# A change to a kernel

A Trainium2 kernel in raw Bass. Each change is traced through the code before it is run; then its result is given, and at the end why.

## The inputs

From the reference program:

~~~python
kernel_name = 'mk_macaron_d1_jaxref_r8_1ba0fc'
_drawn_inputs = setup_inputs
def setup_inputs(seed: int=0):
    np.random.seed(seed)
    _w = jnp.asarray
    def _L0_attn_setup():
        import jax, jax.numpy as jnp
        import numpy as np
        DIM = 128
        HEADS = 16
        DIM_HEAD = 64
        INNER = HEADS * DIM_HEAD
        EPS = 1e-10
        def safe_softmax(s):
            m = jnp.max(s, axis=-1, keepdims=True)
            e = jnp.exp(s - m)
            return e / (jnp.sum(e, axis=-1, keepdims=True) + EPS)
        key = jax.random.key(seed)
        ks = jax.random.split(key, 6)
        B, N = (4, 256)
        x = jax.random.normal(ks[0], (B, N, DIM), dtype=jnp.float32)
        s_in = 1.0 / np.sqrt(DIM)
        s_inner = 1.0 / np.sqrt(INNER)
        Wq = jax.random.uniform(ks[1], (INNER, DIM), jnp.float32, -s_in, s_in)
        Wk = jax.random.uniform(ks[2], (INNER, DIM), jnp.float32, -s_in, s_in)
        Wv = jax.random.uniform(ks[3], (INNER, DIM), jnp.float32, -s_in, s_in)
        Wo = jax.random.uniform(ks[4], (DIM, INNER), jnp.float32, -s_inner, s_inner)
        bo = jax.random.uniform(ks[5], (DIM,), jnp.float32, -s_inner, s_inner)
        return {'x': x, 'Wq': Wq, 'Wk': Wk, 'Wv': Wv, 'Wo': Wo, 'bo': bo}
    _L0_attn_in = _L0_attn_setup()
    def _L0_ffn_setup():
        import jax, jax.numpy as jnp
        import numpy as np
        TOP_K = 8
        key = jax.random.key(seed)
        k0, k1, k2, k3, k4 = jax.random.split(key, 5)
        B, S, D, E, F = (4, 256, 128, 64, 96)
        scale = 0.02
        return {'hidden_states': jax.random.normal(k0, (B, S, D), dtype=jnp.float32), 'gate_w': jax.random.normal(k1, (E, D), dtype=jnp.float32) * scale, 'gate_proj': jax.random.normal(k2, (E, D, F), dtype=jnp.float32) * scale, 'up_proj': jax.random.normal(k3, (E, D, F), dtype=jnp.float32) * scale, 'down_proj': jax.random.normal(k4, (E, F, D), dtype=jnp.float32) * scale}
    _L0_ffn_in = _L0_ffn_setup()
    _d = {'L0_attn_x': _L0_attn_in['x'], 'L0_attn_Wq': _L0_attn_in['Wq'], 'L0_attn_Wk': _L0_attn_in['Wk'], 'L0_attn_Wv': _L0_attn_in['Wv'], 'L0_attn_Wo': _L0_attn_in['Wo'], 'L0_attn_bo': _L0_attn_in['bo'], 'L0_ffn_gate_w': _L0_ffn_in['gate_w'], 'L0_ffn_gate_proj': _L0_ffn_in['gate_proj'], 'L0_ffn_up_proj': _L0_ffn_in['up_proj'], 'L0_ffn_down_proj': _L0_ffn_in['down_proj']}
    _x0 = _d['L0_attn_x']
    _d['L0_attn_x'] = jax.random.normal(jax.random.fold_in(jax.random.key(seed), 1), (16, 256, 128), dtype=_x0.dtype)
    del _x0
    return _d
def setup_inputs(seed=0):
    import zlib
    import numpy as np
    out = dict(_drawn_inputs(seed))
    spreads = {}
    factors = {'L0_attn_Wq': 4.633,
     'L0_attn_Wk': 4.598,
     'L0_attn_bo': 2.804,
     'L0_ffn_gate_w': 8.0,
     'L0_ffn_gate_proj': 8.0,
     'L0_ffn_up_proj': 8.0,
     'L0_ffn_down_proj': 8.0}
    for name, (base, spread) in spreads.items():
        noise = np.random.default_rng([zlib.crc32(name.encode()), seed]).standard_normal(out[name].shape)
        drawn = base * np.exp(spread * noise) if base else spread * noise
        out[name] = jnp.asarray(drawn.astype(out[name].dtype))
    for name, factor in factors.items():
        out[name] = (out[name] * factor).astype(out[name].dtype)
    return out
~~~

## The kernel

This version passes the check below. Parts that the changes do not touch are left out, as marked.

~~~python
import concourse.bass as bass
from concourse import mybir
from contextlib import ExitStack
FP32 = mybir.dt.float32
FP32R = mybir.dt.float32r
ALU = mybir.AluOpType
ACT = mybir.ActivationFunctionType
AX = mybir.AxisListType
P = 128
D = 128
BATCH, SEQ = 16, 256
E, F, TOP_K = 64, 96, 8
HEADS, DH = 16, 64
INNER = HEADS * DH
LN_EPS, SOFTMAX_EPS = 1e-5, 1e-10
TILES = BATCH * SEQ // P
BT = 4
NB = BT * P
BLOCKS = TILES // BT
GE = 4
GROUPS = E // GE
FS = P // GE
CPG = F // FS
CHUNKS = GROUPS * CPG
GW = CPG * P
UNROLL = 2
GPL = 2
LAG = 3
PAIR_CHUNKS = UNROLL * CHUNKS
STATS_AT, NORM_AT, TURN_AT, SPLIT_AT, LOGIT_AT, SHIFT_AT = 3, 6, 9, 11, 14, 17
EXP_AT, PROB_AT, TOP_AT, PICK_AT, WEIGHT_AT, WTURN_AT, WCOPY_AT = 19, 22, 25, 28, 31, 34, 36
PAIRS = HEADS // 2
def macaron_block(nc, x, wq, wk, wv, wo, bo, gate_w, gate_proj, up_proj, down_proj, out):
    x_v = x.rearrange("b (p s) d -> p b (s d)", s=2)
    out_v = out.rearrange("b (p s) d -> p b (s d)", s=2)
    ctx = ExitStack()
    with ctx:
        def sb(name, shape, dt=FP32, scope=ctx):
            return scope.enter_context(nc.sbuf_tensor(name, shape, dt))
        def sem(name):
            return ctx.enter_context(nc.semaphore(name))
        def weight_parts(name, scope=ctx):
            hi = sb(f"{name}_hi", [P, GROUPS, GW], FP32R, scope)
            with nc.sbuf_tensor(f"{name}_raw", [P, GROUPS, GW], FP32) as raw:
                pass
            return raw, hi, sb(f"{name}_lo", [P, GROUPS, GW], FP32R, scope)
        gate_raw, gate_hi, gate_lo = weight_parts("gate")
        up_raw, up_hi, up_lo = weight_parts("up")
        xs = sb("xs", [P, TILES + BT, D])
        spread = sb("spread", [P, GROUPS, P], FP32R)
        ident = sb("ident", [P, P])
        rw = sb("rw", [P, E])
        rw_hi = sb("rw_hi", [P, E], FP32R)
        rw_lo = sb("rw_lo", [P, E], FP32R)
        bias_row = sb("bias_row", [1, D])
        ones_row = sb("ones_row", [1, P])
        stats = sb("stats", [P, BT, 6])
        mean_var = sb("mean_var", [P, BT, 2])
        var_eps = sb("var_eps", [P, BT])
        rstd = sb("rstd", [P, BT])
        neg_half = sb("neg_half", [P, BT])
        spare = sb("spare", [P, 1])
        with ExitStack() as ffn_scope:
            def fb(name, shape, dt=FP32):
                return sb(name, shape, dt, ffn_scope)
            down_raw, down_hi, down_lo = weight_parts("down", ffn_scope)
            act_buf = fb("act_buf", [P, 3, NB])
            h_hi = fb("h_hi", [P, LAG, NB], FP32R)
            h_lo = fb("h_lo", [P, LAG, NB], FP32R)
            xnT_hi = fb("xnT_hi", [P, 2, NB], FP32R)
# ... lines 71 to 78 left out
        with ExitStack() as attn_scope:
            def ab(name, shape, dt=FP32):
                return sb(name, shape, dt, attn_scope)
            wq_s = ab("wq_s", [P, INNER])
            wk_s = ab("wk_s", [P, INNER])
            wv_s = ab("wv_s", [P, INNER])
            wo_s = ab("wo_s", [P, PAIRS, D])
            qkT = ab("qkT", [P, PAIRS, 2, SEQ])
            v_s = ab("v_s", [P, 2, INNER])
            prob = ab("prob", [P, 8, 2, SEQ])
            probT = ab("probT", [P, 4, 2, SEQ])
            ctxT = ab("ctxT", [P, PAIRS, SEQ])
            a_rows = ab("a_rows", [P, 2, D])
            a_xnT = ab("a_xnT", [P, SEQ])
            neg_max = ab("neg_max", [P, HEADS, 2])
            row_sum = ab("row_sum", [P, HEADS, 2])
            row_inv = ab("row_inv", [P, HEADS, 2])
        bank = [ctx.enter_context(nc.psum_tensor(f"bank{i}", [P, 512], FP32)) for i in range(8)]
        consts = sem("consts")
# ... lines 98 to 101 left out
        def feed_forward(block, ph, loads):
            def s(name):
                return sem(f"{name}{ph}")
            NW = len(loads)
            WAYS = [[s(f"weight_in{g}_{m}_") for m in range(NW)] for g in range(GROUPS // GPL)]
# ... lines 107 to 109 left out
            xn_turned, xnT_ready = s("xn_turned"), s("xnT_ready")
            logits_done, shifted, exp_done = s("logits_done"), s("shifted"), s("exp_done")
            weights_ready, weights_turned, wT_ready = s("weights_ready"), s("weights_turned"), s("wT_ready")
            spread_done, gate_done, up_done = s("spread_done"), s("gate_done"), s("up_done")
            silu_done, scaled, h_done = s("silu_done"), s("scaled"), s("h_done")
            hi_done, lo_done, down_done = s("hi_done"), s("lo_done"), s("down_done")
            yT_done, y_turned, x_added = s("yT_done"), s("y_turned"), s("x_added")
            gate_ps, up_ps, w_ps = bank[0:2], bank[2:5], bank[5]
            y_ps, aux = bank[6], bank[7]
            SPLITS = [(g, m) for g in range(GROUPS) for m in range(NW)]
            EARLY = 2 * NW
            def splits_at(c):
                return [n for n in range(EARLY, len(SPLITS)) if (n - EARLY) * CPG // NW == c]
            def split_count(g, m):
                return SPLITS.index((g, m)) + 1
# ... lines 125 to 128 left out
            def positions():
                for c in range(PAIR_CHUNKS + LAG):
                    yield c, c // CHUNKS, c % CHUNKS
            @block.sync
            def _(sp):
                if ph == 0:
                    sp.dma_start(xs[:, 0:BT, :].rearrange("p (b s) d -> p b (s d)", s=2), x_v[:, 0:2, :]).then_inc(x_in, 16)
                for g in range(GROUPS // GPL):
                    for m, (view, raw, _hi, _lo) in enumerate(loads):
                        some = slice(g * GPL, (g + 1) * GPL)
                        sp.dma_start(raw[:, some, :], view[:, some, :]).then_inc(WAYS[g][m], 16)
                if ph == 1:
                    with sp.Fori(0, BLOCKS) as i:
                        sp.wait_ge(x_added, i + 1)
                        sp.dma_start(out_v[:, bass.ds(2 * i, 2), :],
                                     xs[:, bass.ds(BT * i, BT), :].rearrange("p (b s) d -> p b (s d)", s=2)).then_inc(x_out, 16)
                    sp.wait_ge(x_out, 16 * BLOCKS)
            @block.gpsimd
            def _(pool):
                if ph == 0:
                    nc.gpsimd.memset(ident[:, :], 0.0).then_inc(consts, 1)
                    nc.gpsimd.memset(spread[:, :, :].bitcast(FP32), 0.0).then_inc(consts, 1)
                    nc.gpsimd.memset(neg_half[:, :], -0.5).then_inc(consts, 1)
                    nc.gpsimd.memset(xs[:, TILES:TILES + BT, :], 0.0).then_inc(consts, 1)
                    pool.wait_ge(consts, 4)
                    nc.gpsimd.affine_select(out=ident[:, :], in_=ident[:, :], compare_op=ALU.not_equal, fill=1.0,
                                            base=0, pattern=[[-1, P]], channel_multiplier=1).then_inc(consts, 1)
                    wide = spread[:, :, :].rearrange("p g (i k) -> p (g i) k", k=FS)
                    nc.gpsimd.affine_select(out=wide, in_=wide.bitcast(FP32), compare_op=ALU.not_equal, fill=1.0,
                                            base=0, pattern=[[-1, E], [0, FS]], channel_multiplier=1).then_inc(consts, 1)
                    pool.wait_ge(consts, 6)
                    nc.gpsimd.affine_select(out=wide, in_=wide.bitcast(FP32), compare_op=ALU.not_equal, fill=1.0,
                                            base=-E, pattern=[[-1, E], [0, FS]], channel_multiplier=1).then_inc(consts, 1)
                def rstd_of(count):
                    pool.wait_ge(var_ready, count)
                    nc.gpsimd.tensor_tensor(rstd[:, :], var_eps[:, :], neg_half[:, :], ALU.pow).then_inc(rstd_ready, 1)
                rstd_of(1)
                def body(i, first):
                    for c, blk, k in positions():
                        if c < PAIR_CHUNKS and k == STATS_AT:
                            rstd_of(i * UNROLL + blk + 2)
                        if c < PAIR_CHUNKS:
                            pool.wait_ge(hi_done, i * PAIR_CHUNKS + c + 1)
                            if c >= LAG:
                                pool.wait_ge(down_done, i * PAIR_CHUNKS + c - LAG + 1)
                            nc.gpsimd.tensor_tensor(h_lo[:, c % LAG, :], act_buf[:, c % 3, :], h_hi[:, c % LAG, :].bitcast(FP32),
                                                    ALU.subtract).then_inc(lo_done, 1)
                over_pairs(pool, body)
# ... lines 177 to 195 left out
                def body(i, first):
                    for c, blk, k in positions():
                        if c < PAIR_CHUNKS:
                            act.wait_ge(gate_done, i * PAIR_CHUNKS + c + 1)
                            if c >= 3:
                                act.wait_ge(lo_done, i * PAIR_CHUNKS + c - 2)
                            nc.scalar.activation(act_buf[:, c % 3, :], gate_ps[c % 2][:, :], ACT.Silu).then_inc(silu_done, 1)
                        if 1 <= c <= PAIR_CHUNKS:
                            act.wait_ge(h_done, i * PAIR_CHUNKS + c)
                            if c - 1 >= LAG:
                                act.wait_ge(down_done, i * PAIR_CHUNKS + c - LAG)
                            nc.scalar.activation(h_hi[:, (c - 1) % LAG, :], act_buf[:, (c - 1) % 3, :], ACT.Copy).then_inc(hi_done, 1)
                        if first:
                            for n in splits_at(c):
                                high_part(n)
                        if c == CHUNKS + LAG:
                            take_yT(i * PAIR_CHUNKS + CHUNKS)
                        if c < PAIR_CHUNKS and k == EXP_AT:
                            exp_of(i * UNROLL + blk + 2)
                    take_yT(i * PAIR_CHUNKS + PAIR_CHUNKS)
                over_pairs(act, body)
            @block.tensor
            def _(pe):
# ... lines 219 to 222 left out
                def turn_rows(ready, count, done):
                    pe.wait_ge(ready, count)
                    for t in range(BT):
                        last = nc.tensor.transpose(aux[:, t * P:(t + 1) * P], rows[:, t, :], ident[:, :])
                    last.then_inc(done, 1)
# ... lines 228 to 237 left out
                    for t in range(BT):
                        last = nc.tensor.transpose(aux[:, t * P:(t + 1) * P], yT[:, t * P:(t + 1) * P], ident[:, :])
                    last.then_inc(y_turned, 1)
                pe.wait_ge(consts, 7)
                pe.wait_ge(rw_split, 2)
                turn_rows(xn_ready, 1, xn_turned)
                logits(1, 0)
                turn_rows(weights_ready, 2, weights_turned)
                def split_weights(first, blk, g, m):
                    if first and blk == 0 and (g, m) in SPLITS:
                        pe.wait_ge(weight_lo, split_count(g, m))
                def body(i, first):
                    for c, blk, k in positions():
                        if c < PAIR_CHUNKS:
# ... lines 252 to 296 left out
            def _(dve):
                if ph == 0:
                    dve.wait_ge(small_in, 16)
                    nc.vector.tensor_copy(rw_hi[:, :], rw[:, :]).then_inc(rw_split, 1)
                    dve.wait_ge(rw_split, 1)
                    nc.vector.tensor_tensor(rw_lo[:, :], rw[:, :], rw_hi[:, :].bitcast(FP32), ALU.subtract).then_inc(rw_split, 1)
                    dve.wait_ge(x_in, 32)
                    dve.wait_ge(consts, 7)
                CHAIN = 2 + 5 + 7
                def over_experts(a):
                    return a.unsqueeze(2).broadcast_to([P, BT, E])
# ... lines 308 to 369 left out
                STAGES = (STATS_AT, NORM_AT, SPLIT_AT, SHIFT_AT, PROB_AT, TOP_AT, PICK_AT, WEIGHT_AT, WCOPY_AT)
# ... lines 371 to 384 left out
                def body(i, first):
                    for c, blk, k in positions():
                        if c < PAIR_CHUNKS:
                            at = i * PAIR_CHUNKS + c + 1
                            G = c // CPG
# ... lines 390 to 405 left out
                    add_y(i * UNROLL + 2, (i * UNROLL + 1) * BT)
                over_pairs(dve, body)
        def attention(block):
            weights_in, q_scaled = sem("attn_weights_in"), sem("q_scaled")
            chain, var_ready, rstd_ready, xn_ready = sem("a_chain"), sem("a_var_ready"), sem("a_rstd_ready"), sem("a_xn_ready")
            xn_turned, xnT_ready, unit_done = sem("a_xn_turned"), sem("a_xnT_ready"), sem("unit_done")
            unit_taken = sem("unit_taken")
            scores_done, max_done, exp_done, sum_ready, inv_ready, scaled = (
                sem("scores_done"), sem("max_done"), sem("a_exp_done"), sem("sum_ready"), sem("inv_ready"), sem("a_scaled"))
            prob_turned, probT_ready, context_done, ctxT_ready = (sem("prob_turned"), sem("probT_ready"),
                                                                  sem("context_done"), sem("ctxT_ready"))
            out_done, added = sem("out_done"), sem("a_added")
            turn_ps, unit_ps, ctx_ps, out_ps = bank[4:8]
            UNITS = ([("qk", p) for p in range(6)] + [("v", (0, 0)), ("qk", 6), ("v", (1, 0)), ("qk", 7),
                                                       ("v", (0, 1)), ("v", (1, 1))])
            NU = len(UNITS)
            AHEAD = 4
            EXP_AHEAD = 3
            SCALED_AHEAD = 2
            def score_ps(h):
                return bank[h % 4]
            def later(b, h):
                return (b, h) if h < HEADS else (b + 1, h - HEADS)
            @block.sync
            def _(sp):
                for a, b in ((wq_s[:, :], wq), (wk_s[:, :], wk), (wv_s[:, :], wv), (wo_s[:, :, :], wo)):
                    sp.dma_start(a, b).then_inc(weights_in, 16)
                sp.dma_start(bias_row[:, :], bo).then_inc(weights_in, 16)
            @block.gpsimd
            def _(pool):
                nc.gpsimd.memset(ones_row[:, :], 1.0).then_inc(q_scaled, 1)
                pool.wait_ge(weights_in, 16 * 5)
                nc.gpsimd.tensor_scalar(wq_s[:, :], wq_s[:, :], DH ** -0.5, None, ALU.mult).then_inc(q_scaled, 1)
                def rstd_of(n):
                    pool.wait_ge(var_ready, n + 1)
                    nc.gpsimd.tensor_tensor(rstd[:, 0:2], var_eps[:, 0:2], neg_half[:, 0:2], ALU.pow).then_inc(rstd_ready, 1)
                rstd_of(0)
                rstd_of(1)
                with pool.Fori(0, BATCH) as b:
                    rstd_of(b + 2)
            @block.tensor
            def _(pe):
                def turn_xn(n, first):
                    pe.wait_ge(xn_ready, n + 1)
                    if not first:
                        pe.wait_ge(unit_taken, n * NU)
                    for s in range(2):
                        last = nc.tensor.transpose(unit_ps[:, s * P:(s + 1) * P], a_rows[:, s, :], ident[:, :])
                    last.then_inc(xn_turned, 1)
                def unit(n, u):
                    what, w = UNITS[u]
                    if u == 0:
                        pe.wait_ge(xnT_ready, n + 1)
                    else:
                        pe.wait_ge(unit_taken, n * NU + u)
                    if what == "v":
                        s, half = w
                        last = nc.tensor.matmul(unit_ps[:, :], a_xnT[:, s * P:(s + 1) * P],
                                                wv_s[:, half * 512:(half + 1) * 512], start=True, stop=True)
                    else:
                        for m, weights in enumerate((wq_s, wk_s)):
                            last = nc.tensor.matmul(unit_ps[:, m * SEQ:(m + 1) * SEQ], weights[:, w * P:(w + 1) * P],
                                                    a_xnT[:, :], start=True, stop=True)
                    last.then_inc(unit_done, 1)
                def scores(n, p, first=False):
                    pe.wait_ge(unit_taken, n * NU + UNITS.index(("qk", p)) + 1)
                    if not first:
                        pe.wait_ge(exp_done, n * HEADS + 2 * p - 2)
                    for qt in range(2):
                        for hh in range(2):
                            r = DH * hh
                            last = nc.tensor.matmul(score_ps(2 * p + hh)[:, qt * SEQ:(qt + 1) * SEQ],
                                                    qkT[r:r + DH, p, 0, qt * P:(qt + 1) * P], qkT[r:r + DH, p, 1, :],
                                                    start=True, stop=True)
                    last.then_inc(scores_done, 1)
                def turn(b, h):
                    pe.wait_ge(scaled, b * HEADS + h + 1)
                    if h >= 1:
                        pe.wait_ge(probT_ready, b * HEADS + h)
                    for kt in range(2):
                        for qt in range(2):
                            last = nc.tensor.transpose(turn_ps[:, kt * SEQ + qt * P:kt * SEQ + (qt + 1) * P],
                                                       prob[:, h % 8, qt, kt * P:(kt + 1) * P], ident[:, :])
                    last.then_inc(prob_turned, 1)
                def context(b, p):
                    pe.wait_ge(probT_ready, b * HEADS + 2 * p + 2)
                    if p >= 1:
                        pe.wait_ge(ctxT_ready, b * PAIRS + p)
                    for kt in range(2):
                        for hh in range(2):
                            r, h = DH * hh, 2 * p + hh
                            last = nc.tensor.matmul(ctx_ps[r:r + DH, 0:SEQ], v_s[:, kt, h * DH:(h + 1) * DH],
                                                    probT[:, h % 4, kt, :], start=(kt == 0), stop=(kt == 1))
                    last.then_inc(context_done, 1)
                def project(b, s):
                    here = out_ps[:, s * D:(s + 1) * D]
                    for p in range(PAIRS):
                        nc.tensor.matmul(here, ctxT[:, p, s * P:(s + 1) * P], wo_s[:, p, :], start=(p == 0), stop=False)
                    nc.tensor.matmul(here, ones_row[:, :], bias_row[:, :], start=False, stop=True).then_inc(out_done, 1)
                pe.wait_ge(weights_in, 16 * 5)
                pe.wait_ge(q_scaled, 2)
                turn_xn(0, True)
                for u in range(NU):
                    unit(0, u)
# ... lines 510 to 512 left out
                with pe.Fori(0, BATCH) as b:
# ... lines 514 to 520 left out
                            context(b, t - 1)
                        if t in (5, 6):
                            unit(b + 1, UNITS.index(("v", (t - 5, 0))))
                    unit(b + 1, NU - 2)
                    context(b, PAIRS - 1)
                    pe.wait_ge(ctxT_ready, b * PAIRS + PAIRS)
                    project(b, 0)
                    unit(b + 1, NU - 1)
                    project(b, 1)
                    turn_xn(b + 2, False)
            @block.scalar
            def _(act):
                def take_qk(n, p, first):
                    act.wait_ge(unit_done, n * NU + UNITS.index(("qk", p)) + 1)
                    if not first:
                        act.wait_ge(scores_done, n * PAIRS + p + 1 - PAIRS)
                    nc.scalar.activation(qkT[:, p, :, :].rearrange("p a q -> p (a q)"), unit_ps[:, :], ACT.Copy).then_inc(unit_taken, 1)
                def take_v(n, u, first):
                    s, half = UNITS[u][1]
                    act.wait_ge(unit_done, n * NU + u + 1)
                    if not first:
                        act.wait_ge(context_done, n * PAIRS - PAIRS + 4 * (half + 1))
                    nc.scalar.activation(v_s[:, s, half * 512:(half + 1) * 512], unit_ps[:, :], ACT.Copy).then_inc(unit_taken, 1)
                def exps(n, h, first=False):
                    act.wait_ge(max_done, n * HEADS + h + 1)
                    if not first:
                        act.wait_ge(prob_turned, n * HEADS + h - 7)
                    for qt in range(2):
                        last = nc.scalar.activation(prob[:, h % 8, qt, :], score_ps(h)[:, qt * SEQ:(qt + 1) * SEQ], ACT.Exp,
                                                    bias=neg_max[:, h, qt:qt + 1], accum_out=row_sum[:, h, qt:qt + 1])
                    last.then_inc(exp_done, 1)
                def take_turned(b, h):
                    act.wait_ge(prob_turned, b * HEADS + h + 1)
                    if h >= 4:
                        act.wait_ge(context_done, b * PAIRS + (h - 4) // 2 + 1)
                    nc.scalar.activation(probT[:, h % 4, :, :].rearrange("p k q -> p (k q)"), turn_ps[:, :],
                                         ACT.Copy).then_inc(probT_ready, 1)
                for u, (what, w) in enumerate(UNITS):
                    if what == "v":
                        take_v(0, u, True)
                    else:
                        take_qk(0, w, True)
                for h in range(EXP_AHEAD):
                    exps(0, h, True)
                def body(b, first):
                    for h in range(HEADS):
                        t = h // 2
                        take_turned(b, h)
                        if h % 2:
                            take_qk(b + 1, t, False)
                        exps(*later(b, h + EXP_AHEAD), first=first and h + EXP_AHEAD < 8)
                        if h % 2:
                            if t in (5, 6):
                                take_v(b + 1, UNITS.index(("v", (t - 5, 0))), False)
                    take_v(b + 1, NU - 2, False)
                    take_v(b + 1, NU - 1, False)
                body(0, True)
                with act.Fori(1, BATCH) as b:
                    body(b, False)
            @block.vector
            def _(dve):
                CHAIN = 2
                def row(n, s):
                    return xs[:, bass.ds(2 * n + s, 1), :].rearrange("p a d -> p (a d)")
                def normalise(n, part):
                    if part == 0:
                        for s in range(2):
                            last = nc.vector.bn_stats(stats[:, s, :], row(n, s))
                        last.then_inc(chain, 1)
                        dve.wait_ge(chain, n * CHAIN + 1)
                        nc.vector.memset(spare[:, :], 0.0)
                        for s in range(2):
                            last = nc.vector.bn_aggr(mean_var[:, s, :], stats[:, s, :])
                        last.then_inc(chain, 1)
                        dve.wait_ge(chain, n * CHAIN + 2)
                        nc.vector.tensor_scalar(var_eps[:, 0:2], mean_var[:, 0:2, 1], LN_EPS, None, ALU.add).then_inc(var_ready, 1)
                    else:
                        dve.wait_ge(rstd_ready, n + 1)
                        for s in range(2):
                            last = nc.vector.tensor_scalar(a_rows[:, s, :], row(n, s), mean_var[:, s, 0:1], rstd[:, s:s + 1],
                                                           ALU.subtract, ALU.mult)
                        last.then_inc(xn_ready, 1)
                def take_xn(n):
                    dve.wait_ge(xn_turned, n + 1)
                    nc.vector.tensor_copy(a_xnT[:, :], unit_ps[:, 0:SEQ]).then_inc(xnT_ready, 1)
                def maxes(n, h):
                    dve.wait_ge(scores_done, n * PAIRS + h // 2 + 1)
                    nc.vector.tensor_reduce(neg_max[:, h, :], score_ps(h)[:, :].rearrange("p (t k) -> p t k", k=SEQ),
                                            AX.X, ALU.max, negate=True).then_inc(max_done, 1)
                def scale(n, h):
# ... lines 611 to 613 left out
                    nc.vector.reciprocal(row_inv[:, h, :], row_inv[:, h, :]).then_inc(inv_ready, 1)
                    dve.wait_ge(inv_ready, n * HEADS + h + 1)
                    for qt in range(2):
                        last = nc.vector.tensor_scalar(prob[:, h % 8, qt, :], prob[:, h % 8, qt, :], row_inv[:, h, qt:qt + 1],
                                                       None, ALU.mult)
                    last.then_inc(scaled, 1)
                def take_context(b, p):
                    dve.wait_ge(context_done, b * PAIRS + p + 1)
                    nc.vector.tensor_copy(ctxT[:, p, :], ctx_ps[:, 0:SEQ]).then_inc(ctxT_ready, 1)
                normalise(0, 0)
                normalise(0, 1)
                take_xn(0)
                normalise(1, 0)
                normalise(1, 1)
                take_xn(1)
                for h in range(AHEAD):
# ... lines 630 to 632 left out
                with dve.Fori(0, BATCH) as b:
                    for h in range(HEADS):
                        t = h // 2
                        if h % 2 == 0 and t >= 2:
                            take_context(b, t - 2)
                        maxes(*later(b, h + AHEAD))
                        scale(*later(b, h + SCALED_AHEAD))
                        if h == 3:
                            normalise(b + 2, 0)
                        if h == 7:
                            normalise(b + 2, 1)
                    take_context(b, PAIRS - 2)
                    take_context(b, PAIRS - 1)
                    dve.wait_ge(out_done, 2 * b + 2)
                    here = xs[:, bass.ds(2 * b, 2), :]
                    nc.vector.tensor_tensor(here, here, out_ps[:, 0:2 * D].rearrange("p (s d) -> p s d", d=D),
                                            ALU.add).then_inc(added, 1)
# ... lines 650 to 657 left out
_SHAPE = (16, 256, 128)
def kernel(**inputs):
# ... lines 660 to 678 left out
    for name, v in laid.items():
        arrays[f"in_{name}"] = v = _np.ascontiguousarray(v)
        args[name] = nc.dram_tensor(f"in_{name}", v.shape, _mybir.dt.from_np(v.dtype), kind="ExternalInput").ap()
    args["out"] = nc.dram_tensor("out_x", _SHAPE, _mybir.dt.float32, kind="ExternalOutput").ap()
# ... lines 683 to 686 left out
~~~

## The check

Each version is built for the chip and then run in the instruction-level simulator with its race detector on. The run must end, and the outputs must be finite and agree with the reference within bounds. A version can fail by a data race, a semaphore race, a deadlock, NaN or inf, wrong values, a read of memory that it has not written, or a refusal by the build. The simulator fills memory that was never written with NaN and refuses most reads of bytes that still belong to an earlier tile.

## Change 1, to the kernel above

~~~diff
--- before.py
+++ after.py
@@ -30,6 +30,7 @@
 STATS_AT, NORM_AT, TURN_AT, SPLIT_AT, LOGIT_AT, SHIFT_AT = 3, 6, 9, 11, 14, 17
 EXP_AT, PROB_AT, TOP_AT, PICK_AT, WEIGHT_AT, WTURN_AT, WCOPY_AT = 19, 22, 25, 28, 31, 34, 36
 PAIRS = HEADS // 2
+PROB_SLOTS = 4
 def macaron_block(nc, x, wq, wk, wv, wo, bo, gate_w, gate_proj, up_proj, down_proj, out):
     x_v = x.rearrange("b (p s) d -> p b (s d)", s=2)
     out_v = out.rearrange("b (p s) d -> p b (s d)", s=2)
@@ -47,13 +48,10 @@
         gate_raw, gate_hi, gate_lo = weight_parts("gate")
         up_raw, up_hi, up_lo = weight_parts("up")
         xs = sb("xs", [P, TILES + BT, D])
-        spread = sb("spread", [P, GROUPS, P], FP32R)
         ident = sb("ident", [P, P])
         rw = sb("rw", [P, E])
         rw_hi = sb("rw_hi", [P, E], FP32R)
         rw_lo = sb("rw_lo", [P, E], FP32R)
-        bias_row = sb("bias_row", [1, D])
-        ones_row = sb("ones_row", [1, P])
         stats = sb("stats", [P, BT, 6])
         mean_var = sb("mean_var", [P, BT, 2])
         var_eps = sb("var_eps", [P, BT])
@@ -64,6 +62,7 @@
             def fb(name, shape, dt=FP32):
                 return sb(name, shape, dt, ffn_scope)
             down_raw, down_hi, down_lo = weight_parts("down", ffn_scope)
+            spread = fb("spread", [P, GROUPS, P], FP32R)
             act_buf = fb("act_buf", [P, 3, NB])
             h_hi = fb("h_hi", [P, LAG, NB], FP32R)
             h_lo = fb("h_lo", [P, LAG, NB], FP32R)
@@ -79,17 +78,20 @@
         with ExitStack() as attn_scope:
             def ab(name, shape, dt=FP32):
                 return sb(name, shape, dt, attn_scope)
-            wq_s = ab("wq_s", [P, INNER])
-            wk_s = ab("wk_s", [P, INNER])
-            wv_s = ab("wv_s", [P, INNER])
+            w_hi = ab("w_hi", [P, 3, INNER], FP32R)
+            w_lo = ab("w_lo", [P, 3, INNER], FP32R)
             wo_s = ab("wo_s", [P, PAIRS, D])
-            qkT = ab("qkT", [P, PAIRS, 2, SEQ])
+            bias_row = ab("bias_row", [1, D])
+            ones_row = ab("ones_row", [1, P])
+            qk_hi = ab("qk_hi", [P, PAIRS, 2, SEQ], FP32R)
+            qk_lo = ab("qk_lo", [P, PAIRS, 2, SEQ], FP32R)
             v_s = ab("v_s", [P, 2, INNER])
-            prob = ab("prob", [P, 8, 2, SEQ])
+            prob = ab("prob", [P, PROB_SLOTS, 2, SEQ])
             probT = ab("probT", [P, 4, 2, SEQ])
-            ctxT = ab("ctxT", [P, PAIRS, SEQ])
+            ctxT = ab("ctxT", [P, 2, SEQ])
             a_rows = ab("a_rows", [P, 2, D])
-            a_xnT = ab("a_xnT", [P, SEQ])
+            a_xnT_hi = ab("a_xnT_hi", [P, SEQ], FP32R)
+            a_xnT_lo = ab("a_xnT_lo", [P, SEQ], FP32R)
             neg_max = ab("neg_max", [P, HEADS, 2])
             row_sum = ab("row_sum", [P, HEADS, 2])
             row_inv = ab("row_inv", [P, HEADS, 2])
@@ -110,7 +112,7 @@
             xn_turned, xnT_ready = s("xn_turned"), s("xnT_ready")
             logits_done, shifted, exp_done = s("logits_done"), s("shifted"), s("exp_done")
             weights_ready, weights_turned, wT_ready = s("weights_ready"), s("weights_turned"), s("wT_ready")
-            spread_done, gate_done, up_done = s("spread_done"), s("gate_done"), s("up_done")
+            spread_made, spread_done, gate_done, up_done = s("spread_made"), s("spread_done"), s("gate_done"), s("up_done")
             silu_done, scaled, h_done = s("silu_done"), s("scaled"), s("h_done")
             hi_done, lo_done, down_done = s("hi_done"), s("lo_done"), s("down_done")
             yT_done, y_turned, x_added = s("yT_done"), s("y_turned"), s("x_added")
@@ -146,23 +148,22 @@
             @block.gpsimd
             def _(pool):
                 if ph == 0:
+                    nc.gpsimd.memset(neg_half[:, :], -0.5).then_inc(consts, 1)
                     nc.gpsimd.memset(ident[:, :], 0.0).then_inc(consts, 1)
-                    nc.gpsimd.memset(spread[:, :, :].bitcast(FP32), 0.0).then_inc(consts, 1)
-                    nc.gpsimd.memset(neg_half[:, :], -0.5).then_inc(consts, 1)
                     nc.gpsimd.memset(xs[:, TILES:TILES + BT, :], 0.0).then_inc(consts, 1)
-                    pool.wait_ge(consts, 4)
+                    pool.wait_ge(consts, 3)
                     nc.gpsimd.affine_select(out=ident[:, :], in_=ident[:, :], compare_op=ALU.not_equal, fill=1.0,
                                             base=0, pattern=[[-1, P]], channel_multiplier=1).then_inc(consts, 1)
-                    wide = spread[:, :, :].rearrange("p g (i k) -> p (g i) k", k=FS)
-                    nc.gpsimd.affine_select(out=wide, in_=wide.bitcast(FP32), compare_op=ALU.not_equal, fill=1.0,
-                                            base=0, pattern=[[-1, E], [0, FS]], channel_multiplier=1).then_inc(consts, 1)
-                    pool.wait_ge(consts, 6)
-                    nc.gpsimd.affine_select(out=wide, in_=wide.bitcast(FP32), compare_op=ALU.not_equal, fill=1.0,
-                                            base=-E, pattern=[[-1, E], [0, FS]], channel_multiplier=1).then_inc(consts, 1)
                 def rstd_of(count):
                     pool.wait_ge(var_ready, count)
                     nc.gpsimd.tensor_tensor(rstd[:, :], var_eps[:, :], neg_half[:, :], ALU.pow).then_inc(rstd_ready, 1)
                 rstd_of(1)
+                nc.gpsimd.memset(spread[:, :, :].bitcast(FP32), 0.0).then_inc(spread_made, 1)
+                wide = spread[:, :, :].rearrange("p g (i k) -> p (g i) k", k=FS)
+                for n in range(2):
+                    pool.wait_ge(spread_made, n + 1)
+                    nc.gpsimd.affine_select(out=wide, in_=wide.bitcast(FP32), compare_op=ALU.not_equal, fill=1.0,
+                                            base=-E * n, pattern=[[-1, E], [0, FS]], channel_multiplier=1).then_inc(spread_made, 1)
                 def body(i, first):
                     for c, blk, k in positions():
                         if c < PAIR_CHUNKS and k == STATS_AT:
@@ -238,11 +239,12 @@
                     for t in range(BT):
                         last = nc.tensor.transpose(aux[:, t * P:(t + 1) * P], yT[:, t * P:(t + 1) * P], ident[:, :])
                     last.then_inc(y_turned, 1)
-                pe.wait_ge(consts, 7)
+                pe.wait_ge(consts, 4)
                 pe.wait_ge(rw_split, 2)
                 turn_rows(xn_ready, 1, xn_turned)
                 logits(1, 0)
                 turn_rows(weights_ready, 2, weights_turned)
+                pe.wait_ge(spread_made, 3)
                 def split_weights(first, blk, g, m):
                     if first and blk == 0 and (g, m) in SPLITS:
                         pe.wait_ge(weight_lo, split_count(g, m))
@@ -301,7 +303,7 @@
                     dve.wait_ge(rw_split, 1)
                     nc.vector.tensor_tensor(rw_lo[:, :], rw[:, :], rw_hi[:, :].bitcast(FP32), ALU.subtract).then_inc(rw_split, 1)
                     dve.wait_ge(x_in, 32)
-                    dve.wait_ge(consts, 7)
+                    dve.wait_ge(consts, 4)
                 CHAIN = 2 + 5 + 7
                 def over_experts(a):
                     return a.unsqueeze(2).broadcast_to([P, BT, E])
@@ -406,15 +408,16 @@
                     add_y(i * UNROLL + 2, (i * UNROLL + 1) * BT)
                 over_pairs(dve, body)
         def attention(block):
-            weights_in, q_scaled = sem("attn_weights_in"), sem("q_scaled")
+            weights_in, ones_made = sem("attn_weights_in"), sem("ones_made")
+            w_hi_done, w_lo_done, qk_hi_done, projected = sem("w_hi_done"), sem("w_lo_done"), sem("qk_hi_done"), sem("projected")
             chain, var_ready, rstd_ready, xn_ready = sem("a_chain"), sem("a_var_ready"), sem("a_rstd_ready"), sem("a_xn_ready")
-            xn_turned, xnT_ready, unit_done = sem("a_xn_turned"), sem("a_xnT_ready"), sem("unit_done")
+            xn_turned, xnT_hi_done, xnT_ready, unit_done = sem("a_xn_turned"), sem("a_xnT_hi_done"), sem("a_xnT_ready"), sem("unit_done")
             unit_taken = sem("unit_taken")
             scores_done, max_done, exp_done, sum_ready, inv_ready, scaled = (
                 sem("scores_done"), sem("max_done"), sem("a_exp_done"), sem("sum_ready"), sem("inv_ready"), sem("a_scaled"))
             prob_turned, probT_ready, context_done, ctxT_ready = (sem("prob_turned"), sem("probT_ready"),
                                                                   sem("context_done"), sem("ctxT_ready"))
-            out_done, added = sem("out_done"), sem("a_added")
+            added = sem("a_added")
             turn_ps, unit_ps, ctx_ps, out_ps = bank[4:8]
             UNITS = ([("qk", p) for p in range(6)] + [("v", (0, 0)), ("qk", 6), ("v", (1, 0)), ("qk", 7),
                                                        ("v", (0, 1)), ("v", (1, 1))])
@@ -422,20 +425,23 @@
             AHEAD = 4
             EXP_AHEAD = 3
             SCALED_AHEAD = 2
+            w_staged = [prob[:, 0:2, :, :].rearrange("p a b c -> p (a b c)"), prob[:, 2:4, :, :].rearrange("p a b c -> p (a b c)"),
+                        probT[:, 0:2, :, :].rearrange("p a b c -> p (a b c)")]
+            W_SCALE = [DH ** -0.5, 1.0, 1.0]
             def score_ps(h):
                 return bank[h % 4]
             def later(b, h):
                 return (b, h) if h < HEADS else (b + 1, h - HEADS)
             @block.sync
             def _(sp):
-                for a, b in ((wq_s[:, :], wq), (wk_s[:, :], wk), (wv_s[:, :], wv), (wo_s[:, :, :], wo)):
+                for a, b in zip(w_staged, (wq, wk, wv)):
+                    sp.dma_start(a, b).then_inc(weights_in, 16)
+                for a, b in ((wo_s[:, :, :], wo),):
                     sp.dma_start(a, b).then_inc(weights_in, 16)
                 sp.dma_start(bias_row[:, :], bo).then_inc(weights_in, 16)
             @block.gpsimd
             def _(pool):
-                nc.gpsimd.memset(ones_row[:, :], 1.0).then_inc(q_scaled, 1)
-                pool.wait_ge(weights_in, 16 * 5)
-                nc.gpsimd.tensor_scalar(wq_s[:, :], wq_s[:, :], DH ** -0.5, None, ALU.mult).then_inc(q_scaled, 1)
+                nc.gpsimd.memset(ones_row[:, :], 1.0).then_inc(ones_made, 1)
                 def rstd_of(n):
                     pool.wait_ge(var_ready, n + 1)
                     nc.gpsimd.tensor_tensor(rstd[:, 0:2], var_eps[:, 0:2], neg_half[:, 0:2], ALU.pow).then_inc(rstd_ready, 1)
@@ -460,23 +466,27 @@
                         pe.wait_ge(unit_taken, n * NU + u)
                     if what == "v":
                         s, half = w
-                        last = nc.tensor.matmul(unit_ps[:, :], a_xnT[:, s * P:(s + 1) * P],
-                                                wv_s[:, half * 512:(half + 1) * 512], start=True, stop=True)
+                        a, b = slice(s * P, (s + 1) * P), slice(half * 512, (half + 1) * 512)
+                        for n_part, (m_x, m_w) in enumerate(((a_xnT_hi, w_hi), (a_xnT_hi, w_lo), (a_xnT_lo, w_hi))):
+                            last = nc.tensor.matmul(unit_ps[:, :], m_x[:, a], m_w[:, 2, b], start=(n_part == 0), stop=(n_part == 2))
                     else:
-                        for m, weights in enumerate((wq_s, wk_s)):
-                            last = nc.tensor.matmul(unit_ps[:, m * SEQ:(m + 1) * SEQ], weights[:, w * P:(w + 1) * P],
-                                                    a_xnT[:, :], start=True, stop=True)
+                        a = slice(w * P, (w + 1) * P)
+                        for m in range(2):
+                            for n_part, (m_w, m_x) in enumerate(((w_hi, a_xnT_hi), (w_hi, a_xnT_lo), (w_lo, a_xnT_hi))):
+                                last = nc.tensor.matmul(unit_ps[:, m * SEQ:(m + 1) * SEQ], m_w[:, m, a], m_x[:, :],
+                                                        start=(n_part == 0), stop=(n_part == 2))
                     last.then_inc(unit_done, 1)
                 def scores(n, p, first=False):
                     pe.wait_ge(unit_taken, n * NU + UNITS.index(("qk", p)) + 1)
                     if not first:
                         pe.wait_ge(exp_done, n * HEADS + 2 * p - 2)
                     for qt in range(2):
-                        for hh in range(2):
-                            r = DH * hh
-                            last = nc.tensor.matmul(score_ps(2 * p + hh)[:, qt * SEQ:(qt + 1) * SEQ],
-                                                    qkT[r:r + DH, p, 0, qt * P:(qt + 1) * P], qkT[r:r + DH, p, 1, :],
-                                                    start=True, stop=True)
+                        for n_part, (m_q, m_k) in enumerate(((qk_hi, qk_hi), (qk_hi, qk_lo), (qk_lo, qk_hi))):
+                            for hh in range(2):
+                                r = slice(DH * hh, DH * hh + DH)
+                                last = nc.tensor.matmul(score_ps(2 * p + hh)[:, qt * SEQ:(qt + 1) * SEQ],
+                                                        m_q[r, p, 0, qt * P:(qt + 1) * P], m_k[r, p, 1, :],
+                                                        start=(n_part == 0), stop=(n_part == 2))
                     last.then_inc(scores_done, 1)
                 def turn(b, h):
                     pe.wait_ge(scaled, b * HEADS + h + 1)
@@ -485,7 +495,7 @@
                     for kt in range(2):
                         for qt in range(2):
                             last = nc.tensor.transpose(turn_ps[:, kt * SEQ + qt * P:kt * SEQ + (qt + 1) * P],
-                                                       prob[:, h % 8, qt, kt * P:(kt + 1) * P], ident[:, :])
+                                                       prob[:, h % PROB_SLOTS, qt, kt * P:(kt + 1) * P], ident[:, :])
                     last.then_inc(prob_turned, 1)
                 def context(b, p):
                     pe.wait_ge(probT_ready, b * HEADS + 2 * p + 2)
@@ -497,13 +507,18 @@
                             last = nc.tensor.matmul(ctx_ps[r:r + DH, 0:SEQ], v_s[:, kt, h * DH:(h + 1) * DH],
                                                     probT[:, h % 4, kt, :], start=(kt == 0), stop=(kt == 1))
                     last.then_inc(context_done, 1)
-                def project(b, s):
-                    here = out_ps[:, s * D:(s + 1) * D]
-                    for p in range(PAIRS):
-                        nc.tensor.matmul(here, ctxT[:, p, s * P:(s + 1) * P], wo_s[:, p, :], start=(p == 0), stop=False)
-                    nc.tensor.matmul(here, ones_row[:, :], bias_row[:, :], start=False, stop=True).then_inc(out_done, 1)
+                def project(b, p):
+                    pe.wait_ge(ctxT_ready, b * PAIRS + p + 1)
+                    if p == 0:
+                        nc.tensor.matmul(out_ps[:, 0:2 * D].rearrange("p (s d) -> p s d", d=D), ones_row[:, :],
+                                         bias_row[:, :].unsqueeze(1).broadcast_to([1, 2, D]), start=True, stop=False)
+                    for s in range(2):
+                        last = nc.tensor.matmul(out_ps[:, s * D:(s + 1) * D], ctxT[:, p % 2, s * P:(s + 1) * P], wo_s[:, p, :],
+                                                start=False, stop=(p == PAIRS - 1 and s == 1))
+                    last.then_inc(projected, 1)
                 pe.wait_ge(weights_in, 16 * 5)
-                pe.wait_ge(q_scaled, 2)
+                pe.wait_ge(ones_made, 1)
+                pe.wait_ge(w_lo_done, 3)
                 turn_xn(0, True)
                 for u in range(NU):
                     unit(0, u)
@@ -521,12 +536,13 @@
                             context(b, t - 1)
                         if t in (5, 6):
                             unit(b + 1, UNITS.index(("v", (t - 5, 0))))
+                        if t >= 2:
+                            project(b, t - 2)
                     unit(b + 1, NU - 2)
                     context(b, PAIRS - 1)
-                    pe.wait_ge(ctxT_ready, b * PAIRS + PAIRS)
-                    project(b, 0)
+                    project(b, PAIRS - 2)
                     unit(b + 1, NU - 1)
-                    project(b, 1)
+                    project(b, PAIRS - 1)
                     turn_xn(b + 2, False)
             @block.scalar
             def _(act):
@@ -534,7 +550,7 @@
                     act.wait_ge(unit_done, n * NU + UNITS.index(("qk", p)) + 1)
                     if not first:
                         act.wait_ge(scores_done, n * PAIRS + p + 1 - PAIRS)
-                    nc.scalar.activation(qkT[:, p, :, :].rearrange("p a q -> p (a q)"), unit_ps[:, :], ACT.Copy).then_inc(unit_taken, 1)
+                    nc.scalar.activation(qk_hi[:, p, :, :].rearrange("p a q -> p (a q)"), unit_ps[:, :], ACT.Copy).then_inc(qk_hi_done, 1)
                 def take_v(n, u, first):
                     s, half = UNITS[u][1]
                     act.wait_ge(unit_done, n * NU + u + 1)
@@ -544,9 +560,9 @@
                 def exps(n, h, first=False):
                     act.wait_ge(max_done, n * HEADS + h + 1)
                     if not first:
-                        act.wait_ge(prob_turned, n * HEADS + h - 7)
+                        act.wait_ge(prob_turned, n * HEADS + h + 1 - PROB_SLOTS)
                     for qt in range(2):
-                        last = nc.scalar.activation(prob[:, h % 8, qt, :], score_ps(h)[:, qt * SEQ:(qt + 1) * SEQ], ACT.Exp,
+                        last = nc.scalar.activation(prob[:, h % PROB_SLOTS, qt, :], score_ps(h)[:, qt * SEQ:(qt + 1) * SEQ], ACT.Exp,
                                                     bias=neg_max[:, h, qt:qt + 1], accum_out=row_sum[:, h, qt:qt + 1])
                     last.then_inc(exp_done, 1)
                 def take_turned(b, h):
@@ -555,6 +571,9 @@
                         act.wait_ge(context_done, b * PAIRS + (h - 4) // 2 + 1)
                     nc.scalar.activation(probT[:, h % 4, :, :].rearrange("p k q -> p (k q)"), turn_ps[:, :],
                                          ACT.Copy).then_inc(probT_ready, 1)
+                act.wait_ge(weights_in, 16 * 5)
+                for m in range(3):
+                    nc.scalar.activation(w_hi[:, m, :], w_staged[m], ACT.Copy, scale=W_SCALE[m]).then_inc(w_hi_done, 1)
                 for u, (what, w) in enumerate(UNITS):
                     if what == "v":
                         take_v(0, u, True)
@@ -562,21 +581,18 @@
                         take_qk(0, w, True)
                 for h in range(EXP_AHEAD):
                     exps(0, h, True)
-                def body(b, first):
+                with act.Fori(0, BATCH) as b:
                     for h in range(HEADS):
                         t = h // 2
                         take_turned(b, h)
                         if h % 2:
                             take_qk(b + 1, t, False)
-                        exps(*later(b, h + EXP_AHEAD), first=first and h + EXP_AHEAD < 8)
+                        exps(*later(b, h + EXP_AHEAD), first=h + EXP_AHEAD < PROB_SLOTS)
                         if h % 2:
                             if t in (5, 6):
                                 take_v(b + 1, UNITS.index(("v", (t - 5, 0))), False)
                     take_v(b + 1, NU - 2, False)
                     take_v(b + 1, NU - 1, False)
-                body(0, True)
-                with act.Fori(1, BATCH) as b:
-                    body(b, False)
             @block.vector
             def _(dve):
                 CHAIN = 2
@@ -602,7 +618,15 @@
                         last.then_inc(xn_ready, 1)
                 def take_xn(n):
                     dve.wait_ge(xn_turned, n + 1)
-                    nc.vector.tensor_copy(a_xnT[:, :], unit_ps[:, 0:SEQ]).then_inc(xnT_ready, 1)
+                    nc.vector.tensor_copy(a_xnT_hi[:, :], unit_ps[:, 0:SEQ]).then_inc(xnT_hi_done, 1)
+                    dve.wait_ge(xnT_hi_done, n + 1)
+                    nc.vector.tensor_tensor(a_xnT_lo[:, :], unit_ps[:, 0:SEQ], a_xnT_hi[:, :].bitcast(FP32),
+                                            ALU.subtract).then_inc(xnT_ready, 1)
+                def low_qk(n, p):
+                    dve.wait_ge(qk_hi_done, n * PAIRS + p + 1)
+                    nc.vector.tensor_tensor(qk_lo[:, p, :, :].rearrange("p a q -> p (a q)"), unit_ps[:, :],
+                                            qk_hi[:, p, :, :].rearrange("p a q -> p (a q)").bitcast(FP32),
+                                            ALU.subtract).then_inc(unit_taken, 1)
                 def maxes(n, h):
                     dve.wait_ge(scores_done, n * PAIRS + h // 2 + 1)
                     nc.vector.tensor_reduce(neg_max[:, h, :], score_ps(h)[:, :].rearrange("p (t k) -> p t k", k=SEQ),
@@ -614,15 +638,24 @@
                     nc.vector.reciprocal(row_inv[:, h, :], row_inv[:, h, :]).then_inc(inv_ready, 1)
                     dve.wait_ge(inv_ready, n * HEADS + h + 1)
                     for qt in range(2):
-                        last = nc.vector.tensor_scalar(prob[:, h % 8, qt, :], prob[:, h % 8, qt, :], row_inv[:, h, qt:qt + 1],
+                        last = nc.vector.tensor_scalar(prob[:, h % PROB_SLOTS, qt, :], prob[:, h % PROB_SLOTS, qt, :], row_inv[:, h, qt:qt + 1],
                                                        None, ALU.mult)
                     last.then_inc(scaled, 1)
                 def take_context(b, p):
                     dve.wait_ge(context_done, b * PAIRS + p + 1)
-                    nc.vector.tensor_copy(ctxT[:, p, :], ctx_ps[:, 0:SEQ]).then_inc(ctxT_ready, 1)
+                    if p >= 2:
+                        dve.wait_ge(projected, b * PAIRS + p - 1)
+                    nc.vector.tensor_copy(ctxT[:, p % 2, :], ctx_ps[:, 0:SEQ]).then_inc(ctxT_ready, 1)
                 normalise(0, 0)
                 normalise(0, 1)
+                dve.wait_ge(weights_in, 16 * 5)
+                for m in range(3):
+                    dve.wait_ge(w_hi_done, m + 1)
+                    nc.vector.scalar_tensor_tensor(out=w_lo[:, m, :], in0=w_staged[m], scalar=W_SCALE[m],
+                                                   in1=w_hi[:, m, :].bitcast(FP32), op0=ALU.mult, op1=ALU.subtract).then_inc(w_lo_done, 1)
                 take_xn(0)
+                for p in range(PAIRS):
+                    low_qk(0, p)
                 normalise(1, 0)
                 normalise(1, 1)
                 take_xn(1)
@@ -637,13 +670,15 @@
                             take_context(b, t - 2)
                         maxes(*later(b, h + AHEAD))
                         scale(*later(b, h + SCALED_AHEAD))
+                        if h % 2:
+                            low_qk(b + 1, t)
                         if h == 3:
                             normalise(b + 2, 0)
                         if h == 7:
                             normalise(b + 2, 1)
                     take_context(b, PAIRS - 2)
                     take_context(b, PAIRS - 1)
-                    dve.wait_ge(out_done, 2 * b + 2)
+                    dve.wait_ge(projected, b * PAIRS + PAIRS)
                     here = xs[:, bass.ds(2 * b, 2), :]
                     nc.vector.tensor_tensor(here, here, out_ps[:, 0:2 * D].rearrange("p (s d) -> p s d", d=D),
                                             ALU.add).then_inc(added, 1)
~~~

### Trace

1. The diff, in order.
 - New constant `PROB_SLOTS = 4`.
 - `spread` moves from the whole-kernel scope to `ffn_scope`; `bias_row` and `ones_row` move to `attn_scope`.
 - Attention buffers: `wq_s/wk_s/wv_s` become `w_hi/w_lo`, `qkT` becomes `qk_hi/qk_lo`, `a_xnT` becomes a hi/lo pair, `prob` goes from 8 slots to 4, `ctxT` from 8 to 2.
 - Feed-forward: new `spread_made`; `consts` now ends at 4; `spread` is built in each phase.
 - Attention semaphores: `ones_made`, `w_hi_done`, `w_lo_done`, `qk_hi_done`, `projected`, `xnT_hi_done`; `q_scaled` and `out_done` go.
 - Weights are staged in `prob` and `probT`, then split by ACT and DVE.
 - Units and scores become three FP32R products; `project` runs per pair into bank 7; DVE gains `low_qk`; the ACT loop starts at 0.

2. Space, bytes per partition. Outside the scopes: four gate/up parts of 16*384*4 = 24576 give 98304 (each raw is freed before its lo is allocated); `xs` 18432, `ident` 512, three `rw` 768, `stats` 96, `mean_var` 32, three small 48, `spare` 4. Sum 118196. Attention: `w_hi/w_lo` 24576, `wo_s` 4096, two rows 1024, `qk_hi/qk_lo` 32768, `v_s` 8192, `prob` 8192, `probT` 8192, `ctxT` 2048, `a_rows` 1024, the xnT pair 2048, three of 128 are 384. Sum 92544. Total 210740, against about 212992 usable by the Trainium skill's SBUF page. That leaves about 2,100 bytes, with only a few small buffers to pad. The feed-forward side moves 8192 inside its scope and loses 1024 outside, so it shrinks.

3. `consts`: memsets of `neg_half`, `ident`, `xs` tail give 3; the pool waits 3; the `ident` select gives 4. PE and DVE wait 4, the full count. `neg_half` is read by `rstd_of` after that same pool wait.

4. Could `spread` be stale in phase 1, after attention reused its bytes? The rebuild is outside `if ph == 0`. Memset gives `spread_made` 1, select n=0 waits 1 and gives 2, select n=1 waits 2 and gives 3, and PE waits 3 before its body. Pool builds it straight after `rstd_of(1)`; the PE wait stands after the first block's prologue, which needs only that first rstd on the printed lines. No cycle appears. The order between blocks rests on unprinted block construction that the existing overlay of `down` already shares.

5. Staging. `prob[:, 0:2]` flattens to 2*2*256 = 1024 = INNER, likewise slots 2:4 and `probT[:, 0:2]`. All five DMAs are awaited at 80 by ACT and DVE, never at a partial count. Can an exp overwrite slot 0 while DVE still reads the staged wq? PE waits `w_lo_done` 3 before `turn_xn(0, True)`; the first exp needs `max_done`, which needs scores, which need that PE work. The first `probT` write is later still. Thus the staged bytes are dead before reuse. The arithmetic is `w*scale - hi`, with the 1/8 only for q; DVE has two SBUF inputs starting on the same quadrant, and ACT computes a scaled copy.

6. Units. For qk, each m runs its three products before the next m, so the second `start` clears bits only after the first half is complete. The v unit is one 512-column group. In scores, qt is outermost: both heads finish three products for qt=0 before qt=1 starts. The two heads lie on row tiles 0 and 64 but in different banks, so the row-tile collision described in the skill's PSUM page does not arise.

7. Unit hand-over. ACT copies bank 5 to `qk_hi` and raises `qk_hi_done`; DVE waits n*8+p+1, subtracts and raises `unit_taken`. ACT raises `unit_taken` for v. Can two engines' increments meet a wait out of order? Each `unit(n,u)` waits n*12+u first, so increment u+1 cannot exist before increment u. For n=0: qk0..qk5 give 1..6 (DVE), v gives 7 (ACT), qk6 gives 8, v 9, qk7 10, then 11 and 12. A wait on any count names one increment. Bank 5 reads by ACT and DVE are separated by `qk_hi_done`. Overwriting `qk_hi[p]` waits for the previous batch's scores, and `qk_lo` follows it.

8. `take_xn`: hi copy, wait n+1, subtraction with one PSUM input, then `xnT_ready`. Unit 0 waits that, so bank 5 is not overwritten early. The next `turn_xn` follows all units of the previous batch, so both halves are free.

9. Prob slots. `exps(b, h+3)` waits `prob_turned` b*16+h, meaning head h-1 has left the slot. ACT has already passed `take_turned(b,h)`, a wait for b*16+h+1. For h=0 the wait is skipped on every trip, not merely the first: head 3 reuses slot 3 of the previous batch's head 15. `take_turned(b,0)` waited b*16+1, which covers head 15. At h=13 it becomes (b+1, 0), waiting b*16+13: head 12 turned, correct for slot 0.

10. `project`. The p=0 matmul has a [128, 2, 128] output and a stride-zero [1,2,128] moving operand; it sets all 256 columns with `start=True`, and every later matmul accumulates. Nothing else starts a group in bank 7 meanwhile. Only the last s=1 matmul has `stop`; the PSUM page says that flag changes nothing on hardware. Is bank 7 free at the next batch? `project(b+1,0)` waits `ctxT_ready` (b+1)*8+1, raised by a DVE copy behind the residual add; VectorE's queue is strict FIFO, so the add's reads are over.

11. `ctxT` slots: `take_context(b,p)`, p>=2, waits `projected` b*8+p-1, which is project p-2, the slot's last reader. For p=0 and 1 the previous trip's add waited all eight. p=7 waits b*8+6, project 5.

12. Deadlock, trip t. PE lines 514 to 520 are partly left out; the printed remainder gives context t-1 and project t-2. Project t-2 needs `take_context` t-2 at DVE h=2t, which needs context t-2 (PE trip t-1) and project t-4 (PE trip t-2). `low_qk(b+1,t)` at DVE h=2t+1 needs ACT `take_qk` there, needing turn 2t+1, whose scaling was DVE iteration 2t-1, and unit qk t, whose predecessor was taken at 2t-1 or by ACT. At the tail: `unit` NU-2 needs `low_qk` 7; context 7 needs `take_context` 6, which needs project 4 (t=6); project 6, unit NU-1 and project 7 follow without a backward edge. In the prologue DVE runs all eight `low_qk` before normalising n=1; PE's units need only those and ACT.

13. ACT loop from 0: at b=0, `take_qk(1,t)` waits scores t+1, `take_v(1,..)` waits context 4 or 8; all are met within that trip. Batch 16 and 17 rows are the zeroed tail, ending at index 35 of 36.

14. Weighing: no fault found. The riskiest access is `low_qk`'s second read of bank 5, closed by its own `unit_taken` increment gating the next unit. Remaining doubt lies with the margin of about 2,100 bytes, the single `stop` in bank 7 and the unprinted PE lines. The forecast is that it passes.

Verdict before the run: it passes the check (chance of passing: 82 in 100).

### Result

The version passed the check.

## Why change 1 passed

A near version deadlocked:

~~~text
DeadlockException: Deadlock detected!
simulate(): machine quiescent with 20 timeline(s) still parked — deadlock:
  core 0 I-7042: parked on SemWait { wait: SyncWait { sync_type: semaphore, id: 163, ant_name: Some("a_var_ready"), wait_mode: sem_ge_imm, wait_value: Some(2), wait_reg: None }, receive_overhead_ns: 35 }
  core 0 I-7059: parked on SemWait { wait: SyncWait { sync_type: semaphore, id: 159, ant_name: Some("w_lo_done"), wait_mode: sem_ge_imm, wait_value: Some(3), wait_reg: None }, receive_overhead_ns: 12 }
[cut]
~~~

From that version to this one:

~~~diff
--- before.py
+++ after.py
@@ -649,5 +649,4 @@
                 normalise(0, 0)
                 normalise(0, 1)
-                take_xn(0)
                 dve.wait_ge(weights_in, 16 * 5)
                 for m in range(3):
@@ -655,4 +654,5 @@
                     nc.vector.scalar_tensor_tensor(out=w_lo[:, m, :], in0=w_staged[m], scalar=W_SCALE[m],
                                                    in1=w_hi[:, m, :].bitcast(FP32), op0=ALU.mult, op1=ALU.subtract).then_inc(w_lo_done, 1)
+                take_xn(0)
                 for p in range(PAIRS):
                     low_qk(0, p)
~~~

The easiest place to break was the order of DVE's prologue. PE now issues `pe.wait_ge(w_lo_done, 3)` before `turn_xn(0, True)`, and DVE alone raises `w_lo_done`. `take_xn(0)` waits for `xn_turned`, which only `turn_xn` raises. In this version the three `scalar_tensor_tensor` splits stand ahead of `take_xn(0)`, so DVE reaches count 3 without any wait on PE: `normalise(0, 0)` and `normalise(0, 1)` need only `chain` and the pool's `rstd_ready`, and the splits need `weights_in` and `w_hi_done`, which ACT raises without waiting on PE.

The near version had `take_xn(0)` before the splits. DVE then waited for `xn_turned` 1, PE waited for `w_lo_done` 3, and neither could move. The message shows `w_lo_done` parked at 3, which is PE's wait. It also shows `a_var_ready` parked at 2: the pool's `rstd_of(1)`, starved because `normalise(1, 0)` lies behind DVE's stuck point. DVE's own wait is in the cut part, likely `xn_turned`.

The rule comes from the code: each queue meets its waits in program order, so an increment placed behind a wait that depends on it never comes. PE's wait also protects the staged bytes, since PE starts nothing that leads to a write of `prob` before all splits are done.

The trace in hindsight. The forecast was right. Step 5 holds the deciding wait, "PE waits `w_lo_done` 3 before `turn_xn(0, True)`", but uses it only for the staged bytes. Step 12 claims to cover deadlock in the prologue and starts at the `low_qk` calls; the place of `take_xn(0)` after the splits was never tested, so the nearest hang was missed. Its sentence "PE's units need only those and ACT" is false: `unit(0, 0)` also waits for `xnT_ready`, which `take_xn(0)` raises. Step 7's "Each `unit(n,u)` waits n*12+u first" fails for u=0 in the same way: that unit waits for `xnT_ready`, and for n > 0 the count n*12 is waited for by `turn_xn`; the conclusion about the order of increments stands.

Step 2's total recounts to 210740, leaving about 2,100 bytes; the build accepts it. Step 9's counts and step 11's `projected` values recount as stated. The result settles the doubts about space and the single `stop` in bank 7 for the checker only; on the chip, not run. Step 12 rested partly on left-out PE lines, step 4 on unprinted block construction.

To carry over. When a change adds a prologue wait on one engine for work done by another, check that the second engine issues that work before any of its own waits that need the first engine to have passed.
